# A change to a kernel

A Trainium2 kernel in raw Bass. Each change is traced through the code before it is run; then its result is given, and at the end why.

## The inputs

The reference program's inputs, by name, type and shape:

~~~text
x: float32 [4, 256, 512]
ctx_4096: float32 [4, 1601, 512]
L0_xattn_Wq: float32 [512, 512]
L0_xattn_Wk: float32 [512, 128]
L0_xattn_Wv: float32 [512, 128]
L0_xattn_Wo: float32 [512, 512]
L0_ffn_gate_w: float32 [16, 512]
L0_ffn_u: float32 [896, 512]
L0_ffn_g: float32 [896, 512]
L0_ffn_d: float32 [512, 896]
~~~

## The kernel

This version passes the check below. Parts that the changes do not touch are left out, as marked.

~~~python
from contextlib import ExitStack
import concourse.bass as bass
from concourse import mybir
F32 = mybir.dt.float32
F32R = mybir.dt.float32r
U32 = mybir.dt.uint32
ACT = mybir.ActivationFunctionType
ALU = mybir.AluOpType
AX = mybir.AxisListType
P = 128
B, S, D = 4, 256, 512
SK = 1601
C = D // P
HEADS, KV, HD = 32, 8, 16
REP = HEADS // KV
QC = REP * S
TILES = (SK + P - 1) // P
LAST = SK - (TILES - 1) * P
GROUPS = B * KV
NQ = QC // P
PIECES = 4
PIECE = 402
STARTS = [min(i * (PIECE - 2), SK - PIECE) for i in range(PIECES)]
UNITS = NQ * PIECES
FOUR = 4
E, INTER = 16, 56
F = E * INTER
FC = F // P
EPS = 1e-5
CONSTS = 9
PARTS = ((0, 0), (0, 1), (1, 0))
ZROW, MROW = 64, 96
SROWS = MROW + 2
KB = 1024
AT_IDENT, AT_EPS, AT_NUMBERS = 0, KB // 2, KB // 2 + 64
AT_ATT = KB
AT_WO = 33 * KB
AT_TURNED = 41 * KB
AT_V = 83 * KB
AT_WORK = 109 * KB
AT_EARLY_END = AT_WORK + 23 * KB
AT_RES = AT_WORK + 17 * KB
AT_XN = AT_RES + 16 * KB
AT_WT = AT_XN + 32 * KB
AT_GATE = 181 * KB
AT_WO_PARTS = 185 * KB
AT_GATE_RAW = 201 * KB
AT_EXPAND = 204 * KB
class Plan:
    pass
class Programs:
    def __init__(self, sync, gpsimd, tensor, scalar, vector):
        self.sync, self.gpsimd, self.tensor, self.scalar, self.vector = sync, gpsimd, tensor, scalar, vector
def k_base(nc):
    return (nc.sbuf_base + 63) // 64 * 64
def product(pe, out, lhsT, rhs, chunks, first=True, last=True, between=None):
    steps = [(p, q, c) for p, q in PARTS for c in chunks]
    for i, (p, q, c) in enumerate(steps):
        mm = pe.matmul(out, lhsT(p, c), rhs(q, c), start=first and i == 0,
                       stop=last and i == len(steps) - 1)
        if between and (i + 1) % len(chunks) == 0:
            between()
    return mm
def project(nc, k):
    base = [k_base(nc) + AT_EARLY_END]
    def sb(name, shape, dt):
        size = 4
        for n in shape[1:]:
            size *= n
        t = nc.alloc_sbuf_tensor_at(name, shape, dt, offset=base[0])
        base[0] += (size + 63) // 64 * 64
        return t
    def sem(name):
        return k.sem(name)
# ... lines 75 to 115 left out
    QU = 8
    X_TILES = B * S // P
    def tiles(r):
        return 4 if r < 3 else 1
    def rows(r):
        return P if r < 3 else LAST
    def bank_no(r, j):
        return (4 * r + j) % 3
    FIRST_TILES, LAST_TILE = range(3), range(3, 4)
    def following(b, r):
        return b + (r + 1) // 4, (r + 1) % 4
    def is_first(b, r):
        return isinstance(b, int) and (b, r) == (0, 0)
    def first_tile(b, r):
        return 0 if is_first(b, r) else X_TILES + TILES * b + 4 * r
    def product_no(b, r):
        return 0 if is_first(b, r) else QU + 4 * b + r
    def x_tile(u, j):
        return 4 * (u + 1) + j
    def q_no(u, m):
        return 1 + 4 * u + m
    def sync(sp):
        def load_x(u):
            if u == 1:
                sp.wait_ge(turned, 4)
            sp.dma_start(tok[1 - u][:], x_tok[512 * u:512 * u + 512, :].rearrange("(t p) d -> p t d", p=P)
                         ).then_inc(tok_loaded[1 - u], 16)
        def load(b, r):
            if isinstance(b, int) and b == 0 and r < 2:
                if r == 1:
                    sp.wait_ge(turned, x_tile(1, 0))
            elif r < 2:
                sp.wait_ge(turned, first_tile(b - 1, r + 2) + tiles(r + 2))
            else:
                sp.wait_ge(turned, X_TILES + TILES * b + 4 * (r - 1))
            src = k.ctx[bass.ds(b, 1), 512 * r:512 * r + P * (tiles(r) - 1) + rows(r), :]
            sp.dma_start(tok[r % 2][0:rows(r), 0:tiles(r), :],
                         src.rearrange("o (t p) d -> p (o t) d", p=rows(r))).then_inc(tok_loaded[r % 2], 16)
        def store_k(b, r):
            sp.wait_ge(kq_lo, product_no(b, r) + 1)
            n = P * (tiles(r) - 1) + rows(r)
            for part in range(2):
                sp.dma_start(k.k_dram[part, bass.ds(P * b, P), 512 * r:512 * r + n],
                             out[r % 2][part][:, 0:n].bitcast(F32)).then_inc(stored[r % 2], 16)
        def store_q(u):
            for m in range(C):
                n = q_no(u, m)
                sp.wait_ge(kq_lo, n + 1)
                for part in range(2):
                    dst = k.q_dram[part, 2 * D * u:2 * D * (u + 1), :].rearrange("(b n) q -> n b q", b=2)
                    sp.dma_start(dst[P * m:P * (m + 1)], out[n % 2][part][:].bitcast(F32)
                                 .rearrange("p (b q) -> p b q", b=2)).then_inc(stored[n % 2], 16)
        def load_weights(i, w_dram, lo, hi):
            sp.dma_start(wraw[:, :, lo:hi], w_dram.rearrange("(c p) n -> p c n", p=P)).then_inc(w_loaded[i], 16)
# ... lines 170 to 181 left out
        def batch(b):
            for r in range(4):
                load(b, r)
                if r < 3:
                    store_k(b - 1, r + 1)
            store_k(b, 0)
# ... lines 188 to 196 left out
        for r in range(1, 4):
            store_k(B - 1, r)
    def gpsimd(pool):
        nc.gpsimd.memset(k.ident[:], 0.0).then_inc(id_zero, 1)
        pool.wait_ge(id_zero, 1)
        nc.gpsimd.affine_select(out=k.ident[:], in_=k.ident[:], compare_op=ALU.not_equal, fill=1.0, base=0,
                                pattern=[[-1, P]], channel_multiplier=1).then_inc(id_ready, 1)
        for i, (lo, hi) in enumerate(((D + P, D + 2 * P), (D, D + P), (0, D))):
            pool.wait_ge(w_loaded[i], 16)
            nc.gpsimd.tensor_copy(w[0][:, :, lo:hi], wraw[:, :, lo:hi]).then_inc(w_hi_done, 1)
            pool.wait_ge(w_hi_done, i + 1)
            nc.gpsimd.tensor_tensor(w[1][:, :, lo:hi], wraw[:, :, lo:hi], w[0][:, :, lo:hi].bitcast(F32),
                                    ALU.subtract).then_inc(w_ready, 1)
        pool.wait_ge(w_ready, 3)
        for i in range(2):
            k.fix_rows(pool, i)
        nc.gpsimd.memset(k.expand[:].bitcast(F32), 0.0).then_inc(consts, 1)
        nc.gpsimd.iota(k.expert_no[:], [[1, E]], base=0, channel_multiplier=0,
                       allow_small_or_imprecise_dtypes=True).then_inc(consts, 1)
        for i in range(2):
            nc.gpsimd.memset(band[i][:], 0.5).then_inc(consts, 1)
        pool.wait_ge(consts, 4)
        for i in range(2):
            nc.gpsimd.affine_select(out=band[i][:], in_=band[i][:], compare_op=ALU.is_ge, fill=0.0,
                                    base=INTER * E * i, pattern=[[1, F]], channel_multiplier=-INTER
                                    ).then_inc(consts, 1)
            pool.wait_ge(consts, 5 + 2 * i)
            nc.gpsimd.affine_select(out=band[i][:], in_=band[i][:], compare_op=ALU.is_ge, fill=0.0,
                                    base=INTER - 1 - INTER * E * i, pattern=[[-1, F]], channel_multiplier=INTER
                                    ).then_inc(consts, 1)
            pool.wait_ge(consts, 6 + 2 * i)
        nc.gpsimd.tensor_tensor(k.expand[0:2 * E, :], band[0][:], band[1][:], ALU.add).then_inc(consts, 1)
    def tensor(pe):
        early = iter(range(UNITS))
        def row():
            step = next(early, None)
            if step is not None:
                k.rows_step_pe(pe, 0, 0, step)
        def turn_ctx(b, r, some, between=None):
            if some[0] == 0:
                pe.wait_ge(tok_loaded[r % 2], 16 if is_first(b, r) else 16 * (2 + 2 * b + r // 2))
                if r == 0 and not is_first(b, r) or isinstance(b, int) and (b, r) == (0, 1):
                    pe.wait_ge(turn_lo, first_tile(b, r))
# ... lines 240 to 250 left out
        def turn_x(u, some):
            for j in some:
                t = x_tile(u, j)
                pe.wait_ge(ln_done, 4 * u + j + 1)
                pe.wait_ge(turn_lo, t - 2)
                for c in range(C):
                    mm = pe.transpose(turn_bank[t % 3][:, P * c:P * (c + 1)], tok[1 - u][:, j, P * c:P * (c + 1)],
                                      k.ident[:])
                mm.then_inc(turned, 1)
        def q_of(u, turn_next):
            pe.wait_ge(turn_lo, x_tile(u + 1, 0))
            pe.wait_ge(w_ready, 3)
            for m in range(C):
                n = q_no(u, m)
                if n >= 2:
                    pe.wait_ge(kq_lo, n - 1)
                product(pe, kq_bank[n % 2], lambda p, c: w[p][:, c, P * m:P * (m + 1)],
                        lambda p, c: tokT[1 - u][p][:, c, :], range(C)).then_inc(kq_ready, 1)
                if m > 0 and m < C - 1:
                    turn_next((FIRST_TILES, LAST_TILE)[m - 1])
# ... lines 271 to 308 left out
    def scalar(act):
        act.sem_inc(v_free, 1)
        def turn_part(slot, j, t, np_, bank):
            act.wait_ge(turned, t + 1)
            src = turn_bank[bank].rearrange("p (c n) -> p c n", c=C)[:, :, 0:np_]
            nc.scalar.activation(tokT[slot][0][:, :, P * j:P * j + np_], src, ACT.Copy).then_inc(turn_hi, 1)
        def turn_x(u, some):
            if u == 1:
                act.wait_ge(kq_ready, 1)
            for j in some:
                turn_part(1 - u, j, x_tile(u, j), P, x_tile(u, j) % 3)
        def turn_ctx(b, r, some):
            if isinstance(b, int) and (b, r) == (0, 1):
                act.wait_ge(kq_ready, q_no(1, 0))
            elif some[0] == 0 and not is_first(b, r):
                act.wait_ge(kq_ready, QU + 4 * b + r - 1)
            for j in some[:tiles(r)]:
                turn_part(r % 2, j, first_tile(b, r) + j, rows(r), bank_no(r, j))
        def q_of(u, turn_next):
            for m in range(C):
                n = q_no(u, m)
                act.wait_ge(kq_ready, n + 1)
                if n >= 2:
                    act.wait_ge(stored[n % 2], 32 * (n // 2))
                nc.scalar.activation(out[n % 2][0][:], kq_bank[n % 2], ACT.Copy).then_inc(kq_hi, 1)
                if m > 0 and m < C - 1:
                    turn_next((FIRST_TILES, LAST_TILE)[m - 1])
        def unit(b, r, then):
# ... lines 337 to 354 left out
            src = v_bank[0:np_, 0:P * n].rearrange("p (t h d) -> p t h d", t=n, h=2)
            nc.scalar.activation(dst, src, ACT.Copy).then_inc(v_free, 1)
        def std_of(u):
            act.wait_ge(var_ready, 4 * (u + 1))
            nc.scalar.activation(std[:, 4 * u:4 * u + 4], mean_var[:, 4 * u:4 * u + 4, 1], ACT.Sqrt,
                                 bias=k.eps[:]).then_inc(std_ready, 1)
# ... lines 361 to 374 left out
    def vector(dve):
        dve.sem_inc(k.rows_free, 3)
        def turn_part(slot, j, t, np_, bank):
            dve.wait_ge(turn_hi, t + 1)
            src = turn_bank[bank].rearrange("p (c n) -> p c n", c=C)[:, :, 0:np_]
            hi, lo = (tokT[slot][p][:, :, P * j:P * j + np_] for p in range(2))
            nc.vector.tensor_tensor(lo, src, hi.bitcast(F32), ALU.subtract).then_inc(turn_lo, 1)
        early = iter(range(UNITS))
        def row():
            step = next(early, None)
            if step is not None:
                k.rows_step_dve(dve, 0, 0, step)
        def turn_ctx(b, r, some, between=None):
            for j in some[:tiles(r)]:
                turn_part(r % 2, j, first_tile(b, r) + j, rows(r), bank_no(r, j))
                if between and j % 2 == 1:
                    between()
        def kq_part(n, slot, cols):
            dve.wait_ge(kq_hi, n + 1)
            nc.vector.tensor_tensor(out[slot][1][:, 0:cols], kq_bank[slot][:, 0:cols],
                                    out[slot][0][:, 0:cols].bitcast(F32), ALU.subtract).then_inc(kq_lo, 1)
        def q_of(u, turn_next):
            for m in range(C):
                kq_part(q_no(u, m), q_no(u, m) % 2, 4 * P)
                if m > 0 and m < C - 1:
                    turn_next((FIRST_TILES, LAST_TILE)[m - 1])
        def unit(b, r, then, between=None):
            for some in (FIRST_TILES, LAST_TILE):
                if then and (some[0] == 0 or then[1] < 3):
                    turn_ctx(*then, some, between)
                if between:
                    for _ in PARTS:
                        between()
            kq_part(product_no(b, r), r % 2, P * (tiles(r) - 1) + rows(r))
# ... lines 409 to 424 left out
        def turn_x(u, some):
            for j in some:
                turn_part(1 - u, j, x_tile(u, j), P, x_tile(u, j) % 3)
# ... lines 428 to 447 left out
def attend(nc, k):
    base = [k_base(nc) + AT_WORK]
    def sb(name, shape, dt):
        size = 4
        for n in shape[1:]:
            size *= n
        t = nc.alloc_sbuf_tensor_at(name, shape, dt, offset=base[0])
        base[0] += (size + 63) // 64 * 64
        return t
    def sem(name):
        return k.sem(name)
    ks, qs = [None] * FOUR, [None] * FOUR
    def operands(i):
        ks[i] = sb(f"ks{i}", [P, SK], F32R)
        qs[i] = sb(f"qs{i}", [P, QC], F32R)
    operands(0)
    piece_max = [sb(f"piece_max{i}", [P, UNITS], F32) for i in range(2)]
    neg_max = [sb(f"neg_max{i}", [P, NQ], F32) for i in range(2)]
    max_hi = [sb(f"max_hi{i}", [NQ, P], F32R) for i in range(2)]
    max_lo = [sb(f"max_lo{i}", [NQ, P], F32R) for i in range(2)]
    operands(1)
    assert base[0] - k_base(nc) <= AT_EARLY_END
    assert base[0] - k_base(nc) >= AT_RES
    operands(2)
    assert base[0] - k_base(nc) >= AT_XN
    operands(3)
    vg = [sb(f"vg{i}", [P, TILES, 2 * HD], F32) for i in range(2)]
    probs = [sb(f"probs{i}", [P, QC], F32) for i in range(FOUR)]
    pv = [sb(f"pv{i}", [P, S], F32) for i in range(2)]
    sums = sb("sums", [P, FOUR * QC // P], F32)
    inv_sums = sb("inv_sums", [P, FOUR * QC // P], F32)
    inv = sb("inv", [P, 2, S], F32)
    att = sb("att", [P, 2, S], F32)
    tick = sb("tick", [P, 1], F32)
    assert base[0] - k_base(nc) <= AT_GATE
    d_raw = k.at("d_raw", [P, C, F], AT_WO_PARTS)
    gate_raw = k.at("gate_raw", [E, D], AT_GATE_RAW)
    early_bank = [k.bank[:, i, :] for i in (3, 0, 1, 2)]
    score_bank = [k.bank[:, 2 * i:2 * i + 2, :].rearrange("p b n -> p (b n)") for i in range(2)]
    pv_bank = k.bank[:, 4, 0:S]
    row_bank = [k.bank[:, 5 + i, :] for i in range(3)]
    fixed_rows = sem("fixed_rows")
    loaded = [sem(f"qk_loaded{i}") for i in range(FOUR)]
    max_loaded = [sem(f"max_loaded{i}") for i in range(FOUR)]
# ... lines 492 to 503 left out
    inv_stored = sem("inv_stored")
    inv_loaded = sem("inv_loaded")
    att_ready = sem("att_ready")
    att_hi, att_lo = sem("att_hi"), sem("att_lo")
    d_loaded, gate_loaded, wo_loaded = sem("d_loaded"), sem("gate_loaded"), sem("wo_loaded")
    turned = sem("w_turned")
    copied = [sem(f"w_copied{i}") for i in range(2)]
    gate_lo = sem("gate_lo")
    wo_hi, wo_lo = sem("wo_hi"), sem("wo_lo")
    w_hi, w_lo = sem("w_hi"), sem("w_lo")
    TURNS = GROUPS // FOUR
    MOVES = 16 * (REP + 1)
    FIXED = 3 * FOUR + 4
    AHEAD = TILES + 6
    ONE_BANK = 8 + 8 + 6
    def keys(t):
        return P if t < TILES - 1 else LAST
    def units(part):
        return range(UNITS * part // TILES, UNITS * (part + 1) // TILES)
    def row_steps(g, i, t, last):
        ahead, part = divmod(t + AHEAD - TILES, TILES)
        g, i = g + 1 + ahead, i + 1 + ahead
        steps = []
        for u in units(part):
            if u == 3 and not (last and i > FOUR):
                steps.append((g - 1, i - 1, "max"))
            if not (last and i >= FOUR):
                steps.append((g, i, u))
        return steps
    def index(g, step, last=False):
        if step == "max":
            return (UNITS + 1) * (g + 1) + (2 if not last else -1)
        if isinstance(g, int) and g == 0:
            return step
        return (UNITS + 1) * g - 1 + step + (step >= 3)
    def bank_of(g, step):
        if isinstance(g, int) and g == 0 and step != "max":
            return early_bank[0 if step < ONE_BANK else 1 + (step - ONE_BANK) % 3]
        return row_bank[index(0 if step == "max" or (isinstance(g, int) and g == 0) else 3, step) % 3]
    def first_rows(do):
        for part in range(AHEAD - TILES):
            for u in units(part):
                if u == 3:
                    do(0, 0, "max")
                do(1, 1, u)
    W_UNITS = 3 * FC + 1
    def raw_blocks(n):
        m = n % FC
        if n < 2 * FC:
            return [(k.g_raw, k.u_raw)[n // FC][:, m, P * c:P * (c + 1)] for c in range(C)]
        if n < 3 * FC:
            return [d_raw[:, c, P * m:P * (m + 1)] for c in range(C)]
        return [gate_raw[:, P * c:P * (c + 1)] for c in range(C)]
    def turned_home(n):
        m = n % FC
        if n < 2 * FC:
            return (k.gT_full, k.uT_full)[n // FC][:, :, P * m:P * (m + 1)]
        if n < 3 * FC:
            return k.dT_full[:, m, :].rearrange("p (c n) -> p c n", c=C)
        return k.gateT[0][:, :, 0:E]
    def width(n):
        return P if n < 3 * FC else E
    def turned_bank(n):
        return k.bank[:, n % 4, 0:C * width(n)]
    def turn_slots(last):
        return [divmod(s, TILES) for s in range(1, FOUR * TILES + (0 if last else 1))]
    def stage1_done(engine):
        engine.wait_ge(k.v_done, k.all_v)
        engine.wait_ge(k.v_free, k.all_v + 1)
        engine.wait_ge(k.kq_lo, k.all_kq)
        for i in range(2):
            engine.wait_ge(k.stored[i], k.all_stored)
    def fix_rows(pool, i):
        nc.gpsimd.memset(ks[i][ZROW:MROW, :].bitcast(F32), 0.0).then_inc(fixed_rows, 1)
        nc.gpsimd.memset(ks[i][MROW:SROWS, :].bitcast(F32), 1.0).then_inc(fixed_rows, 1)
        nc.gpsimd.memset(qs[i][ZROW:MROW, :].bitcast(F32), 0.0).then_inc(fixed_rows, 1)
        pool.wait_ge(fixed_rows, 3 * (i + 1))
    def gpsimd(pool):
        stage1_done(pool)
        pool.wait_ge(k.consts, CONSTS)
        for i in range(2, FOUR):
            fix_rows(pool, i)
        for i in range(2):
            nc.gpsimd.memset(vg[i][:, :, HD:], 1.0).then_inc(fixed_rows, 1)
        for p in range(2):
            nc.gpsimd.memset(k.gateT[p][:, :, E:].bitcast(F32), 0.0).then_inc(fixed_rows, 1)
        def copy(h, i):
            for rows, t0, t1 in ((P, 0, TILES - 1), (LAST, TILES - 1, TILES)):
                src = k.v[0:rows, bass.ds(h + i // FOUR, 1), t0:t1, HD * (i % FOUR):HD * (i % FOUR + 1)]
                nc.gpsimd.tensor_copy(vg[i % 2][0:rows, t0:t1, 0:HD],
                                      src.rearrange("p o t d -> p (o t) d")).then_inc(v_ready, 1)
        def after():
            nc.gpsimd.tensor_tensor(tick[:], k.eps[:], k.eps[:], ALU.add)
        def divide(h):
            here = [x[:, bass.ds(2 * h, 2), :] for x in k.att]
            pool.wait_ge(att_lo, h + 1)
            pool.wait_ge(inv_loaded, 32 * (h + 1))
            after()
            nc.gpsimd.tensor_tensor(att[:], here[1].bitcast(F32), inv[:], ALU.mult).then_inc(att_ready, 1)
            pool.wait_ge(att_ready, h + 2)
            nc.gpsimd.tensor_copy(here[0], att[:]).then_inc(att_hi, 1)
            pool.wait_ge(att_hi, h + 1)
            after()
            nc.gpsimd.tensor_tensor(here[1], att[:], here[0].bitcast(F32), ALU.subtract).then_inc(att_lo, 1)
        pool.sem_inc(att_ready, 1)
        pool.sem_inc(att_lo, 1)
        copy(0, 0)
        copy(0, 1)
        pool.wait_ge(wo_loaded, 16)
        for i in range(2):
            pool.wait_ge(copied[i], (3 * FC + 1 - i) // 2)
        nc.gpsimd.tensor_copy(k.wo_part[0][:], k.wo_raw[:]).then_inc(wo_hi, 1)
        pool.wait_ge(wo_hi, 1)
        nc.gpsimd.tensor_tensor(k.wo_part[1][:], k.wo_raw[:], k.wo_part[0][:].bitcast(F32), ALU.subtract
                                ).then_inc(wo_lo, 1)
        def copy_next(h, i):
            pool.wait_ge(pv_done, TILES * (FOUR * h + i + 1))
            copy(h, i + 2)
        for i in range(FOUR):
            copy_next(0, i)
        with pool.Fori(1, TURNS - 1) as h:
            for i in range(FOUR):
                copy_next(h, i)
                if i == 2:
                    divide(h - 1)
        for i in range(FOUR - 2):
            copy_next(TURNS - 1, i)
        divide(TURNS - 2)
        divide(TURNS - 1)
    def load(sp, h, i):
        g = FOUR * h + i
        for part in range(2):
            sp.dma_start(ks[i][2 * HD * part:2 * HD * (part + 1), :].bitcast(F32),
                         k.k_dram[part, bass.ds(HD * g, HD), :].partition_broadcast(2)
                         ).then_inc(loaded[i], 16)
            src = k.q_dram[part, bass.ds(REP * HD * g, REP * HD), :].rearrange("(h d) q -> d h q", h=REP)
            for row in (HD * part, HD * (part + 2)):
                sp.dma_start(qs[i][row:row + HD, :].bitcast(F32).rearrange("d (h q) -> d h q", h=REP),
                             src).then_inc(loaded[i], 16)
    def sync(sp):
        def put_max(g, i, last=False):
            sp.wait_ge(rows_free, index(g, "max", last) + 1 + 3)
            for n, src in enumerate((max_hi, max_lo)):
                row = MROW + n
                sp.dma_start(qs[i % FOUR][row:row + 1, :].bitcast(F32).rearrange("o (j q) -> o j q", j=NQ),
                             src[i % 2][:].bitcast(F32)).then_inc(max_loaded[i % FOUR], 16)
        def put_pv(h, i):
            sp.wait_ge(pv_free, FOUR * h + i + 2)
            for j in range(REP):
                row = 64 * (i % 2) + HD * j
                sp.dma_start(k.att[1][row:row + HD, bass.ds(2 * h + i // 2, 1), :].bitcast(F32)
                             .rearrange("p o q -> p (o q)"), pv[i % 2][32 * j:32 * j + HD, :]
                             ).then_inc(pv_moved[i % 2], 16)
            if i == 0:
                sp.wait_ge(sums_loaded, 16 * (h + 1))
            sp.dma_start(k.sums_dram[REP * i:REP * (i + 1), :], pv[i % 2][HD::32, :]).then_inc(pv_moved[i % 2], 16)
        def load_sums(h):
            for i in range(2):
                sp.wait_ge(pv_moved[i], MOVES * (2 * h + 3))
            sp.wait_ge(inv_ready, h + 1)
            sp.dma_start(sums[:], k.sums_dram.rearrange("(a n) (b q) -> (a n b) q", a=2, b=8)
                         ).then_inc(sums_loaded, 16)
        def replicate(h):
            sp.wait_ge(inv_ready, h + 2)
            sp.wait_ge(att_ready, h + 1)
            sp.dma_start(k.inv_dram.rearrange("(a n) (b q) -> (a n b) q", a=2, b=8), inv_sums[:]
                         ).then_inc(inv_stored, 16)
            sp.wait_ge(inv_stored, 16 * (h + 1))
            for c in range(2):
                src = k.inv_dram[8 * c:8 * (c + 1), :].unsqueeze(1).broadcast_to([8, HD, S])
                sp.dma_start(inv[:, c, :], src).then_inc(inv_loaded, 16)
        stage1_done(sp)
        sp.dma_start(d_raw[:], k.d.rearrange("(c p) f -> p c f", p=P)).then_inc(d_loaded, 16)
# ... lines 677 to 681 left out
        def group(h, i, first):
            put_max(FOUR * h + i + 1, i + 1)
            sp.wait_ge(scores_ready, TILES * (FOUR * h + i + 1))
            load(sp, h + 1, i)
            if i == 1 and not first:
                replicate(h - 1)
            put_pv(h, i)
# ... lines 689 to 695 left out
        for i in range(FOUR):
# ... lines 697 to 700 left out
            if i == FOUR - 1:
                sp.wait_ge(scores_ready, TILES * (GROUPS - 1) + 1)
                sp.dma_start(k.res[:], k.x.rearrange("b (t p) d -> p (b t) d", p=P)).then_inc(k.x_loaded, 16)
            put_pv(TURNS - 1, i)
        load_sums(TURNS - 1)
        replicate(TURNS - 1)
        sp.wait_ge(inv_loaded, 32 * TURNS)
    def rows_step_pe(pe, g, i, step, last=False):
        bank = bank_of(g, step)
        if step == "max":
            pe.wait_ge(max_ready, g + 1)
        if isinstance(g, int) and g == 0 and step != "max" and step < ONE_BANK:
            pe.wait_ge(rows_free, step + 3)
        else:
            pe.wait_ge(rows_free, index(g, step, last) + 1)
        if step == "max":
            pe.transpose(bank[0:NQ, 0:P], neg_max[i % 2][:], k.ident[:]).then_inc(rows_ready, 1)
            return
        if isinstance(g, int) and g < 2 and step == 0:
            pe.wait_ge(fixed_rows, 3 * (g + 1))
        if step == 0:
            pe.wait_ge(loaded[i % FOUR], 24 * (g - i % FOUR) + 96)
        j, piece = divmod(step, PIECES)
        pe.matmul(bank[:, 0:PIECE], qs[i % FOUR][0:MROW, P * j:P * (j + 1)],
                  ks[i % FOUR][0:MROW, STARTS[piece]:STARTS[piece] + PIECE],
                  start=True, stop=True).then_inc(rows_ready, 1)
    def tensor(pe):
        def rows_step(g, i, step, last=False):
            rows_step_pe(pe, g, i, step, last)
        def scores(h, i, t):
            if t == 0:
                pe.wait_ge(max_loaded[i % FOUR], 32 * (h + i // FOUR + 1))
            s = TILES * i + t
            for half in range(2):
                mm = pe.matmul(score_bank[s % 2][0:keys(t), 512 * half:512 * (half + 1)],
                               ks[i % FOUR][0:SROWS, P * t:P * t + keys(t)],
                               qs[i % FOUR][0:SROWS, 512 * half:512 * (half + 1)], start=True, stop=True)
            mm.then_inc(scores_ready, 1)
        def p_v(h, i, t):
            g, s = FOUR * h + i, TILES * i + t
            pe.wait_ge(probs_ready, TILES * g + t + 1)
            if t == 0:
                pe.wait_ge(v_ready, 2 * (g + 1))
                pe.wait_ge(pv_free, g + 1)
            for j in range(REP):
                mm = pe.matmul(pv_bank[32 * j:32 * (j + 1), :], vg[i % 2][0:keys(t), t, :],
                               probs[s % FOUR][0:keys(t), S * j:S * (j + 1)],
                               start=t == 0, stop=t == TILES - 1)
            mm.then_inc(pv_done, 1)
        def slot(h, i, t, last):
            scores(h, i, t)
            steps = row_steps(FOUR * h + i, i, t, last)
            for g, ii, step in steps[:1]:
                rows_step(g, ii, step, last and ii == FOUR - 1)
            p_v(h, *divmod(TILES * i + t - 1, TILES))
            for g, ii, step in steps[1:]:
                rows_step(g, ii, step, last and ii == FOUR - 1)
        def turn_weights(n):
            for at, loaded_sem, count in ((0, k.gu_loaded, 32), (2 * FC, d_loaded, 16), (3 * FC, gate_loaded, 16)):
                if n == at:
                    pe.wait_ge(loaded_sem, count)
            if n >= 4:
                pe.wait_ge(copied[n % 2], n // 2 - 1)
            w = width(n)
            for c, blk in enumerate(raw_blocks(n)):
                mm = pe.transpose(turned_bank(n)[:, w * c:w * (c + 1)], blk, k.ident[0:w, 0:w])
            mm.then_inc(turned, 1)
        weights = iter(range(W_UNITS))
        def row_and_weights(g, i, step):
            n = next(weights, None)
            if n is not None:
                turn_weights(n)
            rows_step(g, i, step)
# ... lines 774 to 777 left out
        for n in weights:
            turn_weights(n)
        pe.wait_ge(fixed_rows, FIXED)
        for i in range(2):
            pe.wait_ge(copied[i], (W_UNITS + 1 - i) // 2)
        pe.wait_ge(gate_lo, 1)
        scores(0, 0, 0)
        for g, ii, step in row_steps(0, 0, 0, False):
# ... lines 786 to 792 left out
    def scalar(act):
# ... lines 794 to 801 left out
        def exponential(h, i, t):
            s = TILES * i + t
            act.wait_ge(scores_ready, TILES * FOUR * h + s + 1)
            nc.scalar.activation(probs[s % FOUR][0:keys(t), :], score_bank[s % 2][0:keys(t), :], ACT.Exp,
                                 scale=HD ** -0.5).then_inc(probs_ready, 1)
        def take_pv(h, i):
            g = FOUR * h + i
            act.wait_ge(pv_done, TILES * (g + 1))
            act.wait_ge(pv_moved[i % 2], MOVES * (2 * h + i // 2 + 1))
            nc.scalar.activation(pv[i % 2][:], pv_bank, ACT.Copy).then_inc(pv_free, 1)
# ... lines 812 to 817 left out
        for i, t in turn_slots(True):
            exponential(TURNS - 1, i, t)
            if t == 0:
                take_pv(TURNS - 1, i - 1)
        take_pv(TURNS - 1, FOUR - 1)
    def invert(dve, turns):
        dve.wait_ge(sums_loaded, 16 * turns + 16)
        nc.vector.reciprocal(inv_sums[:], sums[:]).then_inc(inv_ready, 1)
    def rows_step_dve(dve, g, i, step, last=False):
        bank, n = bank_of(g, step), index(g, step, last)
        dve.wait_ge(rows_ready, n + 1)
        if step == "max":
            nc.vector.tensor_copy(max_hi[i % 2][:], bank[0:NQ, 0:P]).then_inc(max_split, 1)
            dve.wait_ge(max_split, g + 1)
            nc.vector.tensor_tensor(max_lo[i % 2][:], bank[0:NQ, 0:P], max_hi[i % 2][:].bitcast(F32),
                                    ALU.subtract).then_inc(rows_free, 1)
            return
        nc.vector.tensor_reduce(piece_max[i % 2][:, step:step + 1], bank[:, 0:PIECE], AX.X, ALU.max
                                ).then_inc(rows_free, 1)
        if step == UNITS - 1:
            dve.wait_ge(rows_free, n + 1 + 3)
            nc.vector.tensor_reduce(neg_max[i % 2][:], piece_max[i % 2][:].rearrange("p (j c) -> p j c", c=PIECES),
                                    AX.X, ALU.max, negate=True).then_inc(max_ready, 1)
    def vector(dve):
        def rows_step(g, i, step, last=False):
            rows_step_dve(dve, g, i, step, last)
        weights = iter(range(W_UNITS))
        def copy_weights(n):
            src = turned_bank(n).rearrange("p (c n) -> p c n", c=C)
            if n % 2:
                dve.wait_ge(turned, n + 1)
                nc.vector.tensor_copy(turned_home(n), src).then_inc(copied[1], 1)
        def row_and_weights(g, i, step):
            n = next(weights, None)
            if n is not None:
                copy_weights(n)
            rows_step(g, i, step)
# ... lines 855 to 866 left out
        for g, ii, step in row_steps(0, 0, 0, False):
            rows_step(g, ii, step)
        with dve.Fori(0, TURNS - 1) as h:
            for i, t in turn_slots(False):
                for g, ii, step in row_steps(FOUR * h + i, i, t, False):
                    rows_step(g, ii, step)
                if (i, t) == (0, 8):
                    invert(dve, h)
        for i, t in turn_slots(True):
            for g, ii, step in row_steps(FOUR * (TURNS - 1) + i, i, t, True):
                rows_step(g, ii, step, ii == FOUR - 1)
            if (i, t) == (0, 8):
                invert(dve, TURNS - 1)
        dve.wait_ge(scores_ready, TILES * (GROUPS - 2))
        dve.wait_ge(v_ready, 2 * GROUPS)
        for i, (w, parts) in enumerate(((k.gT_full, k.gT), (k.uT_full, k.uT), (k.dT_full, k.dT))):
            if i == 2:
                dve.wait_ge(max_loaded[FOUR - 1], 32 * TURNS)
            nc.vector.tensor_copy(parts[0][:], w[:]).then_inc(w_hi, 1)
            dve.wait_ge(w_hi, i + 1)
            nc.vector.tensor_tensor(parts[1][:], w[:], parts[0][:].bitcast(F32), ALU.subtract).then_inc(w_lo, 1)
    k.att_lo, k.wo_lo, k.w_lo, k.pv_free, k.pv_moved = att_lo, wo_lo, w_lo, pv_free, pv_moved
    k.row_pieces = rows_free, index(GROUPS - 1, UNITS - 1, True) + 1 + 3
    k.all_moved = MOVES * (2 * TURNS + 1)
    k.load, k.fix_rows, k.rows_free = load, fix_rows, rows_free
    k.rows_step_pe, k.rows_step_dve = rows_step_pe, rows_step_dve
    k.invert_last = lambda dve: invert(dve, TURNS)
    return Programs(sync, gpsimd, tensor, scalar, vector)
def mix(nc, k):
    def sem(name):
        return k.sem(name)
    T = S // P
    NT = B * T
    room = {"small": AT_WO, "more": AT_GATE_RAW}
    def tiny(name, shape, dt=F32, where="small"):
        size = 4
        for n in shape[1:]:
            size *= n
        t = k.at(name, shape, room[where], dt)
        room[where] += (size + 63) // 64 * 64
        return t
# ... lines 908 to 932 left out
    turn_hi, turn_lo = sem("xn_hi"), sem("xn_lo")
# ... lines 934 to 937 left out
    step = sem("router_step")
    w_split = sem("w_split")
    wt_turned, wt_ready = sem("wt_turned"), sem("wt_ready")
    wt_zero = sem("wt_zero")
    def gpsimd(pool):
        pool.wait_ge(k.att_lo, GROUPS // FOUR + 1)
        nc.gpsimd.memset(k.wT[:].bitcast(F32), 0.0).then_inc(wt_zero, 1)
    def tensor(pe):
        def project_out(t):
            b, col = t // T, P * (t % T)
            if t % T == 0:
                pe.wait_ge(k.att_lo, 2 * (b + 1) + 1)
            if t >= 2:
                pe.wait_ge(added, t - 1)
            product(pe, wo_bank[t % 2], lambda p, c: k.att[p][:, C * b + c, col:col + P],
                    lambda p, c: k.wo_part[p][:, c, :], range(C)).then_inc(wo_ready, 1)
        def turn(t):
            pe.wait_ge(xn_ready, t + 1)
            if t >= 2:
                pe.wait_ge(turn_lo, t - 1)
            for c in range(C):
                mm = pe.transpose(turn_bank[t % 2][:, P * c:P * (c + 1)], xn[t % 2][:, P * c:P * (c + 1)],
                                  k.ident[:])
            mm.then_inc(turned, 1)
        def logits_of(b):
            pe.wait_ge(turn_lo, T * (b + 1))
            if b == 0:
                pe.wait_ge(k.pv_free, GROUPS + 1)
                pe.wait_ge(*k.row_pieces)
            if b >= 2:
                pe.wait_ge(lt_copied, b - 1)
            product(pe, lt_bank[b % 2], lambda p, c: k.gateT[p][:, c, :],
                    lambda p, c: k.xnT[p][:, c, S * b:S * (b + 1)], range(C)).then_inc(lt_ready, 1)
        pe.wait_ge(k.wo_lo, 1)
        project_out(0)
        project_out(1)
        for t in range(NT):
            if t + 2 < NT:
                project_out(t + 2)
            turn(t)
            if t >= T and t % T == T - 1:
                logits_of(t // T - 1)
        logits_of(B - 1)
        for b in range(B):
            pe.wait_ge(lt_copied, b + 1)
            for t in range(T * b, T * (b + 1)):
                mm = pe.transpose(logit_bank[:, E * t:E * (t + 1)], ltT[:, P * t:P * (t + 1)], k.ident[0:E, 0:E])
        mm.then_inc(logit_turned, 1)
        pe.wait_ge(k.w_lo, 3)
        for m in range(2):
            k.gate_up(pe, 0, m)
        pe.wait_ge(w_split, 1)
        for t in range(NT):
            mm = pe.transpose(wt_bank[0:2 * E, P * t:P * (t + 1)], wparts[:, t, :], k.ident[:])
        mm.then_inc(wt_turned, 1)
    def scalar(act):
        def std_of(t):
            act.wait_ge(var_ready, t + 1)
            nc.scalar.activation(std[:, t:t + 1], mean_var[:, t, 1:2], ACT.Sqrt, bias=k.eps[:]).then_inc(std_ready, 1)
# ... lines 997 to 1019 left out
    def vector(dve):
# ... lines 1021 to 1023 left out
        V = nc.vector
        def add(t):
            res = k.res[:, t, :]
            dve.wait_ge(wo_ready, t + 1)
            V.tensor_tensor(res, wo_bank[t % 2], res, ALU.add).then_inc(added, 1)
            dve.wait_ge(added, t + 1)
            V.bn_stats(stats[:, t, :], res).then_inc(stats_ready, 1)
            dve.wait_ge(stats_ready, t + 1)
            V.bn_aggr(mean_var[:, t, :], stats[:, t, :]).then_inc(var_ready, 1)
        def normalise(t):
            dve.wait_ge(std_ready, t + 1)
            V.reciprocal(rstd[:, t:t + 1], std[:, t:t + 1]).then_inc(rstd_ready, 1)
            dve.wait_ge(rstd_ready, t + 1)
            if t >= 2:
                dve.wait_ge(turned, t - 1)
            V.tensor_scalar(xn[t % 2][:], k.res[:, t, :], mean_var[:, t, 0:1], rstd[:, t:t + 1], ALU.subtract,
                            ALU.mult).then_inc(xn_ready, 1)
        def split(t):
            if t == 0:
                for i in range(2):
                    dve.wait_ge(k.pv_moved[i], k.all_moved)
            dve.wait_ge(turn_hi, t + 1)
            hi, lo = (k.xnT[p][:, :, P * t:P * (t + 1)] for p in range(2))
            V.tensor_tensor(lo, turn_bank[t % 2].rearrange("p (c n) -> p c n", c=C), hi.bitcast(F32),
                            ALU.subtract).then_inc(turn_lo, 1)
# ... lines 1049 to 1059 left out
        def mark(ins):
            done[0] += 1
            ins.then_inc(step, 1)
        def marked():
            dve.wait_ge(step, done[0])
        def over(column):
            return column.broadcast_to([P, NT, E])
# ... lines 1067 to 1103 left out
def experts(nc, k):
    def sem(name):
        return k.sem(name)
    T = S // P
    h = [k.at(f"h_{n}", [P, FC, S], AT_ATT + 7 * KB * i, F32R) for i, n in enumerate(("hi", "lo"))]
    work = AT_ATT + 14 * KB
    BANK = (0, 1, 0, 1, 0, 1, 2)
# ... lines 1111 to 1128 left out
    def turn_slots():
        return [divmod(s, FC) for s in range(2, FC + 2)]
    def sync(sp):
        y = k.y.rearrange("b (t p) d -> p b t d", p=P)
        with sp.Fori(0, B) as b:
            sp.wait_ge(y_ready, T * (b + 1))
            sp.dma_start(y[:, bass.ds(b, 1)].rearrange("p o t d -> p (o t) d"),
                         k.res[:, bass.ds(T * b, T), :]).then_inc(stored, 16)
        sp.wait_ge(stored, 16 * B)
    def gate_up(pe, b, m):
        for i, w in enumerate((k.gT, k.uT)):
            product(pe, gu_bank[BANK[m]][:, S * i:S * (i + 1)], lambda p, c: w[p][:, c, P * m:P * (m + 1)],
                    lambda p, c: k.xnT[p][:, c, bass.ds(S * b, S)], range(C))
    def tensor(pe):
        def first(b, m):
            n = FC * b + m
            if not isinstance(n, int) or n >= 2:
                pe.wait_ge(full_ready, n - 1)
                gate_up(pe, b, m)
            pe.matmul(share_bank[BANK[m]], k.expand[:, P * m:P * (m + 1)], k.wT[:, bass.ds(S * b, S)],
                      start=True, stop=True).then_inc(gu_ready, 1)
        def second(b, m):
            pe.wait_ge(h_ready, FC * b + m + 1)
            if m == 0:
                pe.wait_ge(down_free, b + 1)
            for t in range(T):
                mm = product(pe, down_bank[t], lambda p, c: h[p][:, c, P * t:P * (t + 1)],
                             lambda p, c: k.dT[p][:, c, :], [m], first=m == 0, last=m == FC - 1)
            if m == FC - 1:
                mm.then_inc(down_ready, 1)
        pe.wait_ge(k.wt_ready, 1)
        pe.wait_ge(k.consts, CONSTS)
        first(0, 0)
        first(0, 1)
        with pe.Fori(0, B - 1) as b:
            for i, m in turn_slots():
                first(b + i, m)
                second(b, FC * i + m - 2)
        for i, m in turn_slots():
            if i == 0:
                first(B - 1, m)
            second(B - 1, FC * i + m - 2)
    def scalar(act):
        def gate(b, m):
            act.wait_ge(gu_ready, FC * b + m + 1)
            nc.scalar.activation(tanh[BANK[m]][:], gu_bank[BANK[m]][:, 0:S], ACT.Tanh, scale=0.5
                                 ).then_inc(tanh_ready, 1)
        def hi_part(b, m):
            act.wait_ge(full_ready, FC * b + m + 1)
            nc.scalar.activation(h[0][:, m, :], full[BANK[m]][:], ACT.Copy).then_inc(h_hi, 1)
# ... lines 1179 to 1189 left out
    def vector(dve):
        dve.sem_inc(down_free, 1)
        V = nc.vector
        def gate(b, m):
            n, i = FC * b + m, BANK[m]
            dve.wait_ge(tanh_ready, n + 1)
            V.scalar_tensor_tensor(gated[:], tanh[i][:], 1.0, gu_bank[i][:, 0:S], ALU.add, ALU.mult
                                   ).then_inc(gated_ready, 1)
            dve.wait_ge(gated_ready, n + 1)
            V.tensor_tensor(gated_up[:], gu_bank[i][:, S:2 * S], gated[:], ALU.mult).then_inc(up_ready, 1)
            dve.wait_ge(up_ready, n + 1)
            V.tensor_tensor(full[i][:], share_bank[i], gated_up[:], ALU.mult).then_inc(full_ready, 1)
        def lo_part(b, m):
            dve.wait_ge(h_hi, FC * b + m + 1)
            V.tensor_tensor(h[1][:, m, :], full[BANK[m]][:], h[0][:, m, :].bitcast(F32), ALU.subtract
                            ).then_inc(h_ready, 1)
        def output(b):
            dve.wait_ge(down_ready, b + 1)
            for t in range(T):
                res = k.res[:, bass.ds(T * b + t, 1), :].rearrange("p o d -> p (o d)")
                V.tensor_tensor(res, down_bank[t], res, ALU.add).then_inc(y_ready, 1)
            dve.wait_ge(y_ready, T * (b + 1))
            dve.sem_inc(down_free, 1)
# ... lines 1213 to 1227 left out
def build(nc, x, ctx_4096, wq, wk, wv, wo, gate_w, u, g, d, y):
    with ExitStack() as ctx:
        k = Plan()
        k.x, k.ctx, k.wq, k.wk, k.wv, k.wo, k.gate_w, k.u, k.g, k.d, k.y = x, ctx_4096, wq, wk, wv, wo, gate_w, u, g, d, y
        psum = ctx.enter_context(nc.psum_tensor("psum", [P, 8, 512], F32))
        k.bank = psum
        fixed = k_base(nc)
        def at(name, shape, offset, dt=F32):
            return nc.alloc_sbuf_tensor_at(name, shape, dt, offset=fixed + offset)
        k.at = at
# ... lines 1238 to 1256 left out
        k.k_dram = nc.dram_tensor("k_parts", [2, GROUPS * HD, SK], F32, kind="Internal").ap()
        k.q_dram = nc.dram_tensor("q_parts", [2, B * D, S], F32, kind="Internal").ap()
        k.sums_dram, k.inv_dram = (nc.dram_tensor(n, [FOUR * REP, S], F32, kind="Internal").ap()
                                   for n in ("sums", "inv_sums_dram"))
        k.sem = lambda name: ctx.enter_context(nc.semaphore(name))
        k.gu_loaded = ctx.enter_context(nc.semaphore("gu_loaded"))
        k.x_loaded = ctx.enter_context(nc.semaphore("x_loaded"))
# ... lines 1264 to 1266 left out
        def _(sp):
            for stage in stages:
                if stage.sync:
                    stage.sync(sp)
        @block.gpsimd
        def _(pool):
            for stage in stages:
                if stage.gpsimd:
                    stage.gpsimd(pool)
        @block.tensor
        def _(pe):
            for stage in stages:
                stage.tensor(pe)
        @block.scalar
        def _(act):
            for stage in stages:
                stage.scalar(act)
        @block.vector
        def _(dve):
            for stage in stages:
                stage.vector(dve)
_INS = ['x', 'ctx_4096', 'L0_xattn_Wq', 'L0_xattn_Wk', 'L0_xattn_Wv', 'L0_xattn_Wo', 'L0_ffn_gate_w', 'L0_ffn_u',
        'L0_ffn_g', 'L0_ffn_d']
_OUTS = [((B, S, D), 'float32')]
def kernel(**inputs):
# ... lines 1292 to 1297 left out
    for name in _INS:
        a = _np.ascontiguousarray(inputs[name])
        arrays[f"in_{name}_dram"] = a
        args.append(nc.dram_tensor(f"in_{name}_dram", a.shape, _mybir.dt.from_np(a.dtype), kind="ExternalInput").ap())
    for i, (shape, dtype) in enumerate(_OUTS):
        dt = _mybir.dt.from_np(_np.dtype(dtype))
        args.append(nc.dram_tensor(f"out_{i}_dram", shape, dt, kind="ExternalOutput").ap())
# ... lines 1305 to 1309 left out
~~~

## The check

Each version is built for the chip and then run in the instruction-level simulator with its race detector on. The run must end, and the outputs must be finite and agree with the reference within bounds. A version can fail by a data race, a semaphore race, a deadlock, NaN or inf, wrong values, a read of memory that it has not written, or a refusal by the build. The simulator fills memory that was never written with NaN and refuses most reads of bytes that still belong to an earlier tile.

## Change 1, to the kernel above

~~~diff
--- before.py
+++ after.py
@@ -29,8 +29,10 @@
 EPS = 1e-5
 CONSTS = 9
 PARTS = ((0, 0), (0, 1), (1, 0))
-ZROW, MROW = 64, 96
-SROWS = MROW + 2
+KROWS = 3 * HD
+SROWS = KROWS + 2
+HALF = QC // 2
+ROWS = 64
 KB = 1024
 AT_IDENT, AT_EPS, AT_NUMBERS = 0, KB // 2, KB // 2 + 64
 AT_ATT = KB
@@ -459,7 +461,7 @@
     ks, qs = [None] * FOUR, [None] * FOUR
     def operands(i):
         ks[i] = sb(f"ks{i}", [P, SK], F32R)
-        qs[i] = sb(f"qs{i}", [P, QC], F32R)
+        qs[i] = sb(f"qs{i}", [P, HALF], F32R)
     operands(0)
     piece_max = [sb(f"piece_max{i}", [P, UNITS], F32) for i in range(2)]
     neg_max = [sb(f"neg_max{i}", [P, NQ], F32) for i in range(2)]
@@ -467,9 +469,9 @@
     max_lo = [sb(f"max_lo{i}", [NQ, P], F32R) for i in range(2)]
     operands(1)
     assert base[0] - k_base(nc) <= AT_EARLY_END
-    assert base[0] - k_base(nc) >= AT_RES
     operands(2)
-    assert base[0] - k_base(nc) >= AT_XN
+    assert base[0] - k_base(nc) <= AT_XN
+    base[0] = k_base(nc) + AT_XN
     operands(3)
     vg = [sb(f"vg{i}", [P, TILES, 2 * HD], F32) for i in range(2)]
     probs = [sb(f"probs{i}", [P, QC], F32) for i in range(FOUR)]
@@ -512,8 +514,9 @@
     wo_hi, wo_lo = sem("wo_hi"), sem("wo_lo")
     w_hi, w_lo = sem("w_hi"), sem("w_lo")
     TURNS = GROUPS // FOUR
+    LOADS = 16 * 10
     MOVES = 16 * (REP + 1)
-    FIXED = 3 * FOUR + 4
+    FIXED = 2 * FOUR + 4
     AHEAD = TILES + 6
     ONE_BANK = 8 + 8 + 6
     def keys(t):
@@ -567,6 +570,9 @@
         return k.bank[:, n % 4, 0:C * width(n)]
     def turn_slots(last):
         return [divmod(s, TILES) for s in range(1, FOUR * TILES + (0 if last else 1))]
+    def piece_of(step):
+        j, piece = divmod(step // 2, PIECES)
+        return j, piece, step % 2
     def stage1_done(engine):
         engine.wait_ge(k.v_done, k.all_v)
         engine.wait_ge(k.v_free, k.all_v + 1)
@@ -574,10 +580,9 @@
         for i in range(2):
             engine.wait_ge(k.stored[i], k.all_stored)
     def fix_rows(pool, i):
-        nc.gpsimd.memset(ks[i][ZROW:MROW, :].bitcast(F32), 0.0).then_inc(fixed_rows, 1)
-        nc.gpsimd.memset(ks[i][MROW:SROWS, :].bitcast(F32), 1.0).then_inc(fixed_rows, 1)
-        nc.gpsimd.memset(qs[i][ZROW:MROW, :].bitcast(F32), 0.0).then_inc(fixed_rows, 1)
-        pool.wait_ge(fixed_rows, 3 * (i + 1))
+        for low in (32, 96):
+            nc.gpsimd.memset(ks[i][low:low + 32, :].bitcast(F32), 1.0).then_inc(fixed_rows, 1)
+        pool.wait_ge(fixed_rows, 2 * (i + 1))
     def gpsimd(pool):
         stage1_done(pool)
         pool.wait_ge(k.consts, CONSTS)
@@ -632,21 +637,27 @@
         divide(TURNS - 1)
     def load(sp, h, i):
         g = FOUR * h + i
-        for part in range(2):
-            sp.dma_start(ks[i][2 * HD * part:2 * HD * (part + 1), :].bitcast(F32),
-                         k.k_dram[part, bass.ds(HD * g, HD), :].partition_broadcast(2)
-                         ).then_inc(loaded[i], 16)
-            src = k.q_dram[part, bass.ds(REP * HD * g, REP * HD), :].rearrange("(h d) q -> d h q", h=REP)
-            for row in (HD * part, HD * (part + 2)):
-                sp.dma_start(qs[i][row:row + HD, :].bitcast(F32).rearrange("d (h q) -> d h q", h=REP),
-                             src).then_inc(loaded[i], 16)
+        if isinstance(h, int) and h == 0:
+            sp.wait_ge(fixed_rows, 2 * (i + 1))
+        for half in range(2):
+            at = ROWS * half
+            for row, part, n in ((0, 0, 2), (2 * HD, 1, 1)):
+                sp.dma_start(ks[i][at + row:at + row + n * HD, :].bitcast(F32),
+                             k.k_dram[part, bass.ds(HD * g, HD), :].partition_broadcast(n)
+                             ).then_inc(loaded[i], 16)
+            for row, part in ((0, 0), (HD, 1), (2 * HD, 0)):
+                src = k.q_dram[part, bass.ds(REP * HD * g + HALF // S * HD * half, HALF // S * HD), :]
+                sp.dma_start(qs[i][at + row:at + row + HD, :].bitcast(F32).rearrange("d (h q) -> d h q", q=S),
+                             src.rearrange("(h d) q -> d h q", d=HD)).then_inc(loaded[i], 16)
     def sync(sp):
         def put_max(g, i, last=False):
             sp.wait_ge(rows_free, index(g, "max", last) + 1 + 3)
             for n, src in enumerate((max_hi, max_lo)):
-                row = MROW + n
-                sp.dma_start(qs[i % FOUR][row:row + 1, :].bitcast(F32).rearrange("o (j q) -> o j q", j=NQ),
-                             src[i % 2][:].bitcast(F32)).then_inc(max_loaded[i % FOUR], 16)
+                for half in range(2):
+                    row = ROWS * half + KROWS + n
+                    sp.dma_start(qs[i % FOUR][row:row + 1, :].bitcast(F32).rearrange("o (j q) -> o j q", q=P),
+                                 src[i % 2][NQ // 2 * half:NQ // 2 * (half + 1), :].bitcast(F32)
+                                 ).then_inc(max_loaded[i % FOUR], 16)
         def put_pv(h, i):
             sp.wait_ge(pv_free, FOUR * h + i + 2)
             for j in range(REP):
@@ -716,25 +727,25 @@
         if step == "max":
             pe.transpose(bank[0:NQ, 0:P], neg_max[i % 2][:], k.ident[:]).then_inc(rows_ready, 1)
             return
-        if isinstance(g, int) and g < 2 and step == 0:
-            pe.wait_ge(fixed_rows, 3 * (g + 1))
         if step == 0:
-            pe.wait_ge(loaded[i % FOUR], 24 * (g - i % FOUR) + 96)
-        j, piece = divmod(step, PIECES)
-        pe.matmul(bank[:, 0:PIECE], qs[i % FOUR][0:MROW, P * j:P * (j + 1)],
-                  ks[i % FOUR][0:MROW, STARTS[piece]:STARTS[piece] + PIECE],
+            pe.wait_ge(loaded[i % FOUR], LOADS * (g // FOUR + 1) if isinstance(g, int)
+                       else LOADS // FOUR * (g - i % FOUR) + LOADS)
+        j, piece, half = piece_of(step)
+        rows = slice(ROWS * half, ROWS * half + KROWS)
+        pe.matmul(bank[:, 0:PIECE], qs[i % FOUR][rows, P * j:P * (j + 1)],
+                  ks[i % FOUR][rows, STARTS[piece]:STARTS[piece] + PIECE],
                   start=True, stop=True).then_inc(rows_ready, 1)
     def tensor(pe):
         def rows_step(g, i, step, last=False):
             rows_step_pe(pe, g, i, step, last)
         def scores(h, i, t):
             if t == 0:
-                pe.wait_ge(max_loaded[i % FOUR], 32 * (h + i // FOUR + 1))
+                pe.wait_ge(max_loaded[i % FOUR], 64 * (h + i // FOUR + 1))
             s = TILES * i + t
             for half in range(2):
                 mm = pe.matmul(score_bank[s % 2][0:keys(t), 512 * half:512 * (half + 1)],
-                               ks[i % FOUR][0:SROWS, P * t:P * t + keys(t)],
-                               qs[i % FOUR][0:SROWS, 512 * half:512 * (half + 1)], start=True, stop=True)
+                               ks[i % FOUR][ROWS * half:ROWS * half + SROWS, P * t:P * t + keys(t)],
+                               qs[i % FOUR][ROWS * half:ROWS * half + SROWS, :], start=True, stop=True)
             mm.then_inc(scores_ready, 1)
         def p_v(h, i, t):
             g, s = FOUR * h + i, TILES * i + t
@@ -750,11 +761,9 @@
         def slot(h, i, t, last):
             scores(h, i, t)
             steps = row_steps(FOUR * h + i, i, t, last)
-            for g, ii, step in steps[:1]:
+            for g, ii, step in steps:
                 rows_step(g, ii, step, last and ii == FOUR - 1)
             p_v(h, *divmod(TILES * i + t - 1, TILES))
-            for g, ii, step in steps[1:]:
-                rows_step(g, ii, step, last and ii == FOUR - 1)
         def turn_weights(n):
             for at, loaded_sem, count in ((0, k.gu_loaded, 32), (2 * FC, d_loaded, 16), (3 * FC, gate_loaded, 16)):
                 if n == at:
@@ -832,7 +841,9 @@
             nc.vector.tensor_tensor(max_lo[i % 2][:], bank[0:NQ, 0:P], max_hi[i % 2][:].bitcast(F32),
                                     ALU.subtract).then_inc(rows_free, 1)
             return
-        nc.vector.tensor_reduce(piece_max[i % 2][:, step:step + 1], bank[:, 0:PIECE], AX.X, ALU.max
+        j, piece, half = piece_of(step)
+        at = (NQ // 2 * half + j) * PIECES + piece
+        nc.vector.tensor_reduce(piece_max[i % 2][:, at:at + 1], bank[:, 0:PIECE], AX.X, ALU.max
                                 ).then_inc(rows_free, 1)
         if step == UNITS - 1:
             dve.wait_ge(rows_free, n + 1 + 3)
@@ -881,7 +892,7 @@
         dve.wait_ge(v_ready, 2 * GROUPS)
         for i, (w, parts) in enumerate(((k.gT_full, k.gT), (k.uT_full, k.uT), (k.dT_full, k.dT))):
             if i == 2:
-                dve.wait_ge(max_loaded[FOUR - 1], 32 * TURNS)
+                dve.wait_ge(max_loaded[FOUR - 1], 64 * TURNS)
             nc.vector.tensor_copy(parts[0][:], w[:]).then_inc(w_hi, 1)
             dve.wait_ge(w_hi, i + 1)
             nc.vector.tensor_tensor(parts[1][:], w[:], parts[0][:].bitcast(F32), ALU.subtract).then_inc(w_lo, 1)
~~~

### Trace

1. The diff in order.
- Constants: `KROWS`=48, `SROWS`=50, `HALF`=512, `ROWS`=64 replace `ZROW`/`MROW`.
- `qs[i]` shrinks from 4096 to 2048 bytes. One layout assert goes, another turns to `<= AT_XN`, and operands(3) starts at `AT_XN`, moving every later buffer.
- `LOADS`=160, `FIXED`=12; `piece_of` is added.
- `fix_rows` writes ks rows 32:64 and 96:128. `load` waits on `fixed_rows` and issues ten DMAs.
- `put_max` issues four DMAs. Row matmuls use 48 rows at partition 0 or 64, score matmuls 50 rows.
- `slot` puts all row steps before `p_v`. `piece_max` columns are remapped, and the `max_loaded` waits become 64s.

2. Operand contents. ks rows at+0:32 hold K hi twice, 32:48 hold K lo. qs rows hold Q hi, lo, hi. The sum is hi·hi + hi·lo + lo·hi, the three `PARTS`. Half 1 reads q_dram from 64g+32, two heads of 16 rows, giving [16, 2, 256] into 512 columns. Rows 48 and 49 are ones in ks and max hi/lo in qs. Rows 50:64 are not read. The values are right.

3. Does the ones memset collide with the K lo load in rows 32:48? `sp.wait_ge(fixed_rows, 2 * (i + 1))` is 2, 4, 6, 8 for i=0..3. Pool issues two increments and waits for them before the next pair, so each value means its own pair has landed. Later loads skip the wait, but no later memset touches ks. `FIXED` = 8 + 2 (vg) + 2 (gateT) = 12, and PE waits for it before `scores`. Pool reaches the early pairs after `w_ready` 3, which depends on no operand load. Closed.

4. Counts. A load gives 2·(2+3)·16 = 160. For g=0 the wait is 160; for g=4h+i, 40·4h+160 = 160(h+1); for g=31 it is 160·8. `put_max` gives 64 per group, and `scores` waits 64(h+i//4+1). For group 31 DVE waits 512 = 64·8. These agree.

5. Pieces. Step 0 → j 0, piece 0, half 0, column 0. Step 1 → half 1, column 16. Step 17 → step//2=8, j 2, half 1, column (4+2)·4 = 24. Step 31 → j 3, piece 3, half 1, column 31. neg_max columns 0:4 are half 0; transposed, they are rows 0:4 of max_hi and max_lo, which `put_max` copies for half 0.

6. Row tiles. Row groups 0 and 64 may run concurrently, and the Trainium skill (PSUM page) warns of two row tiles writing one bank. The score halves lie in banks 2i and 2i+1. Row steps rotate through banks 5, 6, 7 with three credits. The first 22 early steps share bank 3, but each waits `rows_free >= step + 3`, meaning every earlier piece was already reduced. Start partitions 0 and 64 with 48 or 50 rows fit a 64-row tile. Closed.

7. Can the new slot order deadlock? At t=8 the units are 2, max, 3. They need DVE, an earlier load and `max_ready`, none of which needs p_v of the same slot. Slot s+1's scores follow p_v(s-1), which waited for exp(s-1), the last reader of that score bank. Invert at (0,8) needs pv of the previous turn, the last of it issued in that turn's slot (4,0). No cycle appears in printed lines.

8. Layout, in bytes from `AT_WORK`. ks takes 6464 and qs 2048, so a pair is 8512. Pair 0 ends at 8512; piece_max, neg_max and max hi/lo add 256+128+2048 to reach 10944; pair 1 ends at 19456 (limit 23552); pair 2 ends at 27968 (`AT_XN` is 33792). Pair 3 spans 33792:42304. `k.res` is 17408:33792 and is loaded after the scores of group 30, when only pair 3 is live. It ends where pair 3 begins. Closed.

9. Buffers behind pair 3, new: vg to 45632, probs to 62016, pv to 64064, sums to 64192, inv_sums to 64320, inv to 66368, att to 68416. Old: pv ended at 66432, sums at 66560, then inv_sums 66560:66688, inv to 68736, att to 70784. `AT_WT` is 33792+32768 = 66560. So inv_sums, inv and att used to lie wholly behind the 32 KiB at `AT_XN`. Now inv_sums and inv lie inside it. The allocation of `k.xnT` is left out. The name and two parts of [P, 4, 1024] fp32 (16 KiB each) match that gap exactly.

10. Which tile of xnT hits them? The lo part starts at 50176 and its chunk c=3 at 62464. inv_sums is columns 432:464, inv is columns 464:976. `split(3)` writes columns 384:512, so it overwrites inv_sums and the first 48 columns of inv.

11. Is `split(3)` ordered after the last use of inv? The last use is `divide(TURNS - 1)`, which waits `inv_loaded` 256 and reads `inv[:]`. Before it, `replicate(7)` reads inv_sums by DMA and writes inv. Besides `turn_hi`, `split(0)` waits only for `pv_moved`, which precedes `load_sums(7)`. That wait covers pv, the old overlap, not inv. `turn(3)` on PE comes after `project_out(5)`, whose wait is `att_lo` 2·3+1 = 7, reached by divide(5). Divide(7) reaches 9, and only `project_out(6)`, behind turn(3), waits for 9. The pool's wait before the wT memset guards wT only. No printed line orders split(3) with divide(7).

12. Could DVE's own order close it? If `add(6)` stood before `split(3)`, wo_ready 7 would imply att_lo 9. That loop is left out, as is the place of `invert_last`. Tiles 4 and up are safe, since turn(4) follows project_out(6). The hi part ends at 50176 and never meets inv.

13. Weight splits write below `AT_RES` as far as the region constants tell. `scores_ready` 390 retires pairs 0 and 1, and `max_loaded` 512 retires the max buffers. Nothing new is found there.

14. Weighing. Operand contents, counts, row tiles and slot order hold. The shrunken layout slides inv_sums and inv under xnT's lo part, where tile 3's write has no printed order with the final replicate DMAs and divide. It depends on the unseen xnT address and DVE loop, but the printed waits point to two unordered accesses of SBUF. The forecast is a data race on inv or inv_sums at the start of the mix stage.

Verdict before the run: it fails with a data race (chance of passing: 40 in 100).

### Result

The version failed with a data race.

~~~text
RaceCondition: Single-core race (core 0)
WRITE(xnT_lo_73) without proper synchronization with prior op READ(inv_sums_121) that updates inv_stored to 128, but this WRITE only waited on inv_stored >= 112. The prior op is SDMA packets on HWDGE queue of SP (qSPDynamicHW) engines 0,1,2,3,4,5,6,7,8,9,10,11,12,13,14,15 (#712 on engine 0).
Prior Instruction I-927 :  SP DMACopy wait:S[att_ready]>=8 out=[dt.float32@inv_sums_dram_set:[[32, 128], [1, 32]]] in=[dt.float32@inv_sums_121_set:[[32, 128], [1, 32]]] queue=qSPDynamicHW mode=Copy oob_is_err=True cce_op=AluOpType.bypass single_packet=False ant_dge_precooked=True  update:S[inv_stored]+=16
Current Instruction I-6667 : DVE TensorTensor wait:S[xn_hi]>=4 out=[dt.float32r@xnT_lo_73_set+384:[[4096, 128], [1024, 4], [1, 128]]] in=[dt.float32@psum_set+1536:[[4096, 128], [1, 512]], dt.float32@xnT_hi_72_set+384:[[4096, 128], [1024, 4], [1, 128]]] op=AluOpType.subtract  update:S[xn_lo]++1
~~~

## Trying a fix

Steps 9 to 11 found it: the write is `split(3)` (`xn_lo`, columns from 384), the read `replicate(7)`'s DMA of `inv_sums`, which raises `inv_stored` to 128; only 112 is ordered. Setting `sums` at `AT_WT` minus 128 restores its old place and those behind it.

~~~diff
--- before.py
+++ after.py
@@ -477,4 +477,5 @@
     probs = [sb(f"probs{i}", [P, QC], F32) for i in range(FOUR)]
     pv = [sb(f"pv{i}", [P, S], F32) for i in range(2)]
+    base[0] = k_base(nc) + AT_WT - 128
     sums = sb("sums", [P, FOUR * QC // P], F32)
     inv_sums = sb("inv_sums", [P, FOUR * QC // P], F32)
~~~

From `AT_WORK`, `sums` takes 66432:66560, `inv_sums` 66560:66688, `inv` ends at 68736 and `att` at 70784, exactly as in the passing kernel. `tick` ends at 70848, below the 73728 of `AT_GATE`. `pv` ends at 64064, so the jump only leaves a gap, and `split(0)` still waits for `pv_moved`. Left is the risk of a second fault in the moved operand pairs, `vg` or `probs`; none shows in printed lines. Chance of passing: 83 in 100.

The patched version passed the check.

The run confirms the cure, in the simulator only; the patched version was not run on a chip. Neither `inv_sums` nor `inv` shares bytes with xnT, so no wait is added. The smaller operands stay; what is given up is the gap 64064:66432, behind `pv`. The 128 is tied to the size of `sums`, and no printed assert checks that `pv` ends below the jump. That xnT ends at `AT_WT` still rests on a left-out allocation.

## Why change 1 failed

The deciding rule comes from the code: sharing bytes is safe only if the later write is ordered after their last use, between engines by a wait or a chain of waits. In the passing kernel the address was the protection, since `inv_sums` began where xnT ended.

A chip would be exposed too: the Trainium skill's DMA page gives the completion semaphore as the ordering, and the DVE write waits on none that covers the last DMA out of `inv_sums`.

The trace in hindsight. The forecast before the first run was right. Steps 9 to 11 decided it, and their offsets and columns hold when recounted.

Step 11 is false in one place: "`project_out(5)`, whose wait is `att_lo` 2·3+1 = 7". The wait stands under `if t % T == 0`, so `project_out(4)` makes it; `project_out(5)` has no `att_lo` wait of its own. The conclusion survives. Its "pv, the old overlap" is also incomplete: `sums`, formerly at 66432:66560, already lay in the last columns of xnT, which tile 7 writes. Steps 9 and 10 also leave out what `sums` now meets: at 64064:64192 it lies in columns 400:432 of chunk 3, which tile 3 writes, and the place of its last reader, `invert_last`, is not printed.

Step 9 leaves out `att`: at 66368:68416 its first 192 bytes also lie inside xnT, in columns 976:1024 of chunk 3. Of the splits only that of tile 7 writes them, and `turn(7)` follows `project_out(6)` with its wait for 9, so that overlap is ordered. Step 6 is incomplete: steps 22 to 31 of group 0 use neither bank 3 nor banks 5 to 7, but rotate through banks 0, 1 and 2 by `early_bank`.

Steps 9 and 10 rested on an inferred address of `k.xnT`, step 12 on an unseen DVE loop. The message bears out the overlap and the missing order for `inv_sums`; it does not name `inv`. Step 13 leaned on region constants for the weight splits. The patched version passed, so the check found no second fault.

To carry over. When a buffer in a sequential layout changes size or place, recompute the offset of every later buffer against regions that a later stage reuses, and for each new overlap find the ordering that covers its last DMA access as well as its last compute use.
